# A change to a kernel

A Trainium2 kernel in raw Bass. Each change is traced through the code before it is run; then its result is given, and at the end why.

## The inputs

From the reference program:

~~~python
kernel_name = 'mk_prb_d2_jaxref_r8_f4cc2d'
~~~

The reference program's inputs, by name, type and shape:

~~~text
L0_attn_hidden_states: float32 [1, 1024, 512]
L0_attn_q_a_w: float32 [512, 192]
L0_attn_q_a_norm_w: float32 [192]
L0_attn_q_b_w: float32 [192, 6144]
L0_attn_kv_a_w: float32 [512, 128]
L0_attn_kv_a_norm_w: float32 [64]
L0_attn_kv_b_w: float32 [64, 8192]
L0_attn_o_w: float32 [4096, 512]
L0_attn_idx_wq_w: float32 [512, 2048]
L0_attn_idx_wk_w: float32 [512, 128]
L0_attn_idx_weights_w: float32 [512, 16]
L0_ffn_w1: float32 [1376, 512]
L0_ffn_w3: float32 [1376, 512]
L0_ffn_w2: float32 [512, 1376]
L0_ffn_lora_A1: float32 [16, 512]
L0_ffn_lora_B1: float32 [1376, 16]
L0_ffn_lora_A3: float32 [16, 512]
L0_ffn_lora_B3: float32 [1376, 16]
L0_ffn_lora_A2: float32 [16, 1376]
L0_ffn_lora_B2: float32 [512, 16]
L1_attn_Wq: float32 [512, 512]
L1_attn_Wkv: float32 [512, 256]
L1_attn_Wo: float32 [512, 512]
L1_attn_bo: float32 [512]
L1_ffn_inter_w: float32 [512, 2048]
L1_ffn_inter_b: float32 [2048]
L1_ffn_output_w: float32 [2048, 512]
L1_ffn_output_b: float32 [512]
~~~

## The kernel

This version passes the check below. Parts that the changes do not touch are left out, as marked.

~~~python
from contextlib import ExitStack
import numpy as np
import concourse.bass as bass
from concourse import mybir
F32 = mybir.dt.float32
F32R = mybir.dt.float32r
BF16 = mybir.dt.bfloat16
ALU = mybir.AluOpType
ACT = mybir.ActivationFunctionType
AX_X = mybir.AxisListType.X
P = 128
S = 1024
D = 512
ST = S // P
DT = D // P
HALF = 512
PAIR = 2 * P
EPS = 1e-5
H = 32
# ... lines 20 to 23 left out
IH, ID, TOPK = 16, 128, 128
LAT = QR + KVR + ROPE + ID + IH
C_KV, C_PE, C_IK, C_IW = QR, QR + KVR, QR + KVR + ROPE, QR + KVR + ROPE + ID
F0, R0 = 1376, 16
LORA_SCALE = 2.0
# ... lines 29 to 32 left out
START = 1
TAKEN = -3.0e38
MASK_OFF = [P * t * (t + 1) // 2 for t in range(ST + 1)]
def f32(ap):
    return ap.bitcast(F32)
class Ctx:
    finished = []
    def __init__(self, nc, stack):
        self.nc, self.stack, self.mine, self.sem_stack = nc, stack, [], ExitStack()
    def sb(self, name, shape, dt=F32):
        return self.stack.enter_context(self.nc.sbuf_tensor(name, shape, dt))
    def sem(self, name):
        s = self.sem_stack.enter_context(self.nc.semaphore(name))
        self.mine.append(s)
        return s
    def sems(self, name, n):
        return [self.sem(f"{name}{i}") for i in range(n)]
# ... lines 50 to 81 left out
EARLY_PAIRS = H // 4
def opening(nc, ce, ix, ps, ident, ident_d, strip, strip_d, x, x_dram, q_b_w, kv_b_w, o_w, wabs_d, wvo_d, idx, xnh, xnl,
            q_a_w, kv_a_w, wk_w, ww_w, qn_w, kvn_w, rope_t, xq, kh, kl, vst, ikh, ikl, aw, sg):
    NP = EARLY_PAIRS
    NS = 3
    NO = 4
    GR = 4
    NM = 2
    TURN = 5
    with ExitStack() as st:
# ... lines 92 to 131 left out
        with nc.Block() as block:
# ... lines 133 to 167 left out
            def _(pe):
# ... lines 169 to 187 left out
                def fold(j):
                    s = j % NS
                    pe.wait_ge(wT_done, START + 2 * j + 2)
                    if j:
                        pe.wait_ge(abs_done, START + j)
                        pe.wait_ge(vo_done, START + j)
                    for a in range(2):
                        for k in range(2):
                            at = (2 * k + a) * 64
                            pe.matmul(ps[:, bank_abs, at:at + 64], wTq[:, s, a, k * P:k * P + P],
                                      wTkv[:, s, 0, a * 64:a * 64 + 64], start=True, stop=True)
                    pe.wait_ge(wo_in[j % NO], START + 16 * (j // NO + 1))
                    for a in range(2):
                        ins = pe.matmul(ps[64 * a:64 * a + 64, bank_vo, :], wTkv[:, s, 1, a * 64:a * 64 + 64],
                                        wo[:, j % NO, a, :], start=True, stop=True)
                    ins.then_inc(folded, 1)
# ... lines 204 to 214 left out
                def turn(t):
                    if t == 0:
                        pe.wait_ge(tok_done, START + 1)
                    if t >= 2:
                        pe.wait_ge(lo_done, START + t - 1)
                    b = 4 + t % 2
                    pe.transpose(ps[:, b, 0:P], kc[:, t], ident[:, :])
                    pe.transpose(ps[:, b, P:2 * P], lat[:, t, C_IK:C_IK + ID], ident[:, :])
                    for k in range(2):
                        ins = pe.transpose(ps[:, b, (2 + k) * P:(3 + k) * P], ql[:, t, k * P:(k + 1) * P], ident[:, :])
                    ins.then_inc(turned, 1)
# ... lines 226 to 246 left out
            def _(act):
                def root(g):
                    act.wait_ge(var_done, START + g + 1)
                    mine = std[:, g * GR:g * GR + GR]
# ... lines 251 to 384 left out
            def _(pool):
# ... lines 386 to 397 left out
                pool.wait_ge(wh_done, START + 1)
                pool.tensor_tensor(wl[:, :, :], w[:, :, :], f32(wh[:, :, :]), ALU.subtract).then_inc(wl_done, 1)
                for j in range(1, NP):
                    copy_rotary(j)
                    if j in (3, 4):
                        pool.wait_ge(ix["wh_done"], START + j - 2)
                        pool.tensor_tensor(ix["wl"][:, j - 3], ix["w"][:, j - 3], f32(ix["wh"][:, j - 3]),
                                           ALU.subtract).then_inc(ix["wl_done"], 1)
def index_weights(cx, ce, wq_w):
    return dict(w=cx.sb("ix_w", [P, 2, DT, P]), wh=cx.sb("ix_wh", [P, 2, DT, P], F32R),
                wl=cx.sb("ix_wl", [P, 2, DT, P], F32R), raw_in=ce.sems("ix_raw_in", 2), wh_done=ce.sem("ix_wh_done"),
                wl_done=ce.sem("ix_wl_done"), projected=ce.sem("ix_projected"), w_v=wq_w.rearrange("(k p) (j a n) -> j p a k n", p=P, a=2, n=ID))
def index_queries(pe, ps, ix, xnh, xnl, a, piece):
    h, k = divmod(piece, DT)
    at = slice(max(h * HALF, P), (h + 1) * HALF)
    out = ps[:, 6:8, :].rearrange("p b n -> p (b n)")[:, at]
# ... lines 414 to 420 stand in the diff
        raw_in, wh_done, wl_done = ix["raw_in"], ix["wh_done"], ix["wl_done"]
        iqh = c.sb("ix_iqh", [P, 2, S], F32R)
        iql = c.sb("ix_iql", [P, 2, S], F32R)
        awc = c.sb("ix_awc", [P, 2, ST])
        sgc = c.sb("ix_sgc", [P, 2, ST])
        r = c.sb("ix_r", [P, 2, S])
        projected = ix["projected"]
        iqh_done, iql_done, wc_done, scored = (
            c.sem("ix_" + n) for n in ("iqh_done", "iql_done", "wc_done", "scored"))
        relu_done = c.sems("ix_relu_done", 2)
        added = c.sems("ix_added", 2)
        fq = c.sb("ix_fq", [P, 2, 2 * QKD])
        fkv = c.sb("ix_fkv", [P, NOPE + VD])
        fo = c.sb("ix_fo", [P, 2, D])
# ... lines 435 to 437 left out
        wvo = c.sb("ix_wvo", [P, D])
        fqkv_in, fo_in, f_turned, fT_done, folded, rot_done, abs_done, vo_done, abs_out, vo_out, rot_passed = (
            c.sem("ix_" + n) for n in ("fqkv_in", "fo_in", "f_turned", "fT_done", "folded", "rot_done", "abs_done",
# ... lines 441 to 444 left out
        NP = IH // 2
# ... lines 446 to 458 left out
        with nc.Block() as block:
            @block.sync
            def _(sp):
# ... lines 462 to 467 left out
                def store_fold(i):
                    sp.wait_ge(rot_done, START + i + 1)
                    sp.wait_ge(abs_done, START + i + 1)
                    sp.dma_start(wabs_d[i + LATE], wabs[:, :, :, :].rearrange("p k a n -> p (k a n)")).then_inc(
                        abs_out, 16)
                    sp.wait_ge(vo_done, START + i + 1)
                    sp.dma_start(wvo_d[i + LATE], wvo[:, :]).then_inc(vo_out, 16)
                load_fold(0)
                with sp.Fori(0, NP - 1) as i:
                    for a in range(2):
                        sp.wait_ge(wl_done, START + i * 2 + 2)
                        for k in range(DT):
                            sp.dma_start(w[:, a, k], w_v[i + 1][:, a, k]).then_inc(raw_in[a], 16)
                    sp.wait_ge(folded, START + i + 1)
# ... lines 482 to 487 stand in the diff
                for landed, count in ix["landed"]:
                    sp.wait_ge(landed, START + count)
            @block.gpsimd
            def _(pool):
                def copy_rotary(i):
                    pool.wait_ge(fqkv_in, START + i * 80 + 80)
                    pause(pool, abs_out, i * 16, rot_passed)
                    for k in range(2):
                        pair = fq[:, k].rearrange("p (a m) -> p a m", a=2)[:, :, NOPE:].rearrange(
                            "p a (n e) -> p a e n", e=2)
# ... lines 498 to 509 stand in the diff
                    if piece == 0:
                        pe.wait_ge(wl_done, START + n + 1)
                    index_queries(pe, ps, ix, xnh, xnl, a, piece)
                def turn_fold(i):
                    pe.wait_ge(fqkv_in, START + i * 80 + 80)
                    pe.wait_ge(abs_done, START + i)
                    pe.wait_ge(vo_done, START + i)
                    for a in range(2):
                        for k in range(2):
                            at = a * PAIR + k * P
                            pe.transpose(ps[:, 4, at:at + P], fq[:, k, a * QKD:a * QKD + NOPE], ident[:, :])
                    pe.transpose(ps[:, 5, 0:P], fkv[:, 0:NOPE], ident[:, :])
                    pe.transpose(ps[:, 5, P:2 * P], fkv[:, NOPE:], ident[:, :]).then_inc(f_turned, 1)
                def fold(i):
                    pe.wait_ge(fT_done, START + i + 1)
                    for a in range(2):
                        for k in range(2):
                            at = 2 * P + (2 * k + a) * 64
                            pe.matmul(ps[:, 5, at:at + 64], fTq[:, a, k * P:k * P + P], fTkv[:, 0, a * 64:a * 64 + 64],
                                      start=True, stop=True)
                    pe.wait_ge(fo_in, START + i * 16 + 16)
                    for a in range(2):
                        ins = pe.matmul(ps[64 * a:64 * a + 64, 4, :], fTkv[:, 1, a * 64:a * 64 + 64], fo[:, a, :],
                                        start=True, stop=True)
# ... lines 534 to 539 stand in the diff
                        pe.wait_ge(relu_done[u % 2], START + i * NU + u // 2)
                        at = slice(t * P, (t + 1) * P)
                        for j, (l, rr) in enumerate(((iqh, ikh), (iqh, ikl), (iql, ikh))):
                            for k0 in range(0, (t + 1) * P, HALF):
                                k1 = min(k0 + HALF, (t + 1) * P)
                                ins = pe.matmul(slots[u % 2][:, k0:k1], l[:, a, at], rr[:, k0:k1],
                                                start=j == 0, stop=j == 2, skip_group_check=True)
                        ins.then_inc(scored, 1)
                        for _ in range(PIECES[t] if more else 0):
                            project(i * 2 + a + 1, 1 - a, piece)
                            piece += 1
                        if (a, t) == (0, 3):
# ... lines 552 to 561 stand in the diff
                    act.wait_ge(raw_in[a], START + j * 64 + 64)
                    act.copy(wh[:, a], w[:, a]).then_inc(wh_done, 1)
                def split_iq(n, a):
                    act.wait_ge(projected, START + n + 1)
# ... lines 566 to 570 left out
                def take_fold(i):
                    act.wait_ge(folded, START + i + 1)
                    act.wait_ge(abs_out, START + i * 16)
                    act.wait_ge(vo_out, START + i * 16)
                    act.copy(wabs[:, :, :, 0:64], ps[:, 5, 2 * P:4 * P].rearrange(
                        "p (k a n) -> p k a n", k=2, a=2)).then_inc(abs_done, 1)
                    act.copy(wvo[:, :], ps[:, 4, :]).then_inc(vo_done, 1)
                def relus(i, a, more, last):
                    act.wait_ge(wc_done, START + i * 2 + a + 1)
                    for t in range(FIRST, ST):
                        if t == SPLIT_AT:
                            if more:
# ... lines 583 to 588 stand in the diff
                            take_fold(i)
                        u = a * NU + t - FIRST
                        act.wait_ge(scored, START + i * 2 * NU + u + 1)
# ... lines 592 to 595 left out
                def body(i, last):
                    relus(i, 0, True, last)
                    relus(i, 1, not last, last)
# ... lines 599 to 601 left out
            def _(dve):
                def split_iq(n, a):
                    dve.wait_ge(iqh_done, START + n + 1)
                    dve.tensor_tensor(iql[:, a, FIRST * P:], ps_iq[:, FIRST * P:], f32(iqh[:, a, FIRST * P:]),
                                      ALU.subtract).then_inc(iql_done, 1)
# ... lines 607 to 610 left out
                def adds(i, a, more):
                    dve.wait_ge(wc_done, START + i * 2 + a + 1)
                    for t in range(FIRST, ST):
                        if t == SPLIT_AT and more:
# ... lines 615 to 619 left out
                        acc = idx[:, MASK_OFF[t]:MASK_OFF[t] + W]
# ... lines 621 to 626 left out
                def body(i, last):
                    adds(i, 0, True)
                    adds(i, 1, not last)
                split_iq(0, 0)
                dve.tensor_copy(awc[:, 0, :], aw[:, :, 0])
# ... lines 632 to 645 stand in the diff
        w2f = c.sb(tag + "_w2f", [P, NC, D])
# ... lines 647 to 671 stand in the diff
            return t.rearrange("p (k n) -> p k n", k=DT)
        def late(k):
            if k == 0:
                return (wh[:, 2:4].rearrange("p a n -> p (a n)"), wl[:, 2:4].rearrange("p a n -> p (a n)"), wh[:, 0],
                        wl[:, 0])
            r, at = (k - 1) % 3, slice(k % 2 * D, (k % 2 + 1) * D)
            return xnh[:, r], xnl[:, r], xnh[:, 3, at], xnl[:, 3, at]
        c.begin()
        with nc.Block() as block:
# ... lines 681 to 718 stand in the diff
                    if u % 2 and u >= 7:
                        second((u - 3) // 2)
                second(NC - 1)
                sp.wait_ge(g_done, START + 2 * NC)
                sp.wait_ge(wl_done, START + NU)
                sp.wait_ge(folded2, START + NC)
                for t in range(ST):
                    sp.dma_start(x[:, t], x_dram[t * P:(t + 1) * P, :]).then_inc(x_in, 16)
# ... lines 727 to 751 stand in the diff
                    pe.wait_ge(a2_low, START + k + 1)
                    if k:
                        pe.wait_ge(w2f_done, START + k)
                    else:
                        pe.wait_ge(b2_low, START + 1)
                    for j in range(DT):
                        o = ps[0:n, 6, j * P:(j + 1) * P]
                        pe.matmul(o, split(w2r[:, k % 2])[:, j, 0:n], ident[:, :], start=True, stop=False,
                                  is_transpose=True, skip_group_check=True)
                        ins = pe.matmul(o, a2s[:, k % 2, 0:n], b2s[:, j * P:(j + 1) * P], start=False, stop=True,
                                        skip_group_check=True)
                    ins.then_inc(folded2, 1)
                def up(u):
                    k, m = divmod(u, 2)
                    n = size[k]
                    pe.wait_ge(wl_done, START + u + 1)
                    for half in range(2):
                        tok = slice(half * HALF, (half + 1) * HALF)
                        if u >= 2:
                            pe.wait_ge(h_done, START + 2 * (u - 2) + half + 1)
                        for j in range(DT):
                            at = slice(j * P, j * P + n)
                            ins = mm3(pe, ps[0:n, 2 * m + half, :], (wh[:, u % 4, at], wl[:, u % 4, at]),
                                      (xnh[:, j, tok], xnl[:, j, tok]), j == 0, j == DT - 1)
                        ins.then_inc(hidden, 1)
                        if half == 0 and m == 1:
                            fold2(k)
                def down(k):
                    n = size[k]
                    gh, gl, w2h, w2l = late(k)
                    pe.wait_ge(w2l_done, START + k + 1)
                    pe.wait_ge(gl_done, START + k + 1)
                    if k == 0:
                        pe.wait_ge(h_done, START + 2 * NU)
                        pe.wait_ge(w2f_done, START + NC)
                    for t in range(ST):
                        at = slice(t * P, (t + 1) * P)
                        ins = mm3(pe, ps[:, t, :], (gh[0:n, at], gl[0:n, at]), (w2h[0:n, :], w2l[0:n, :]), k == 0,
                                  k == NC - 1)
                        if k == NC - 1:
# ... lines 792 to 828 stand in the diff
                    if k >= 2:
                        act.wait_ge(folded2, START + k - 1)
                    act.copy(a2s[:, k % 2, 0:n], a2r[:, k % 2, 0:n]).then_inc(a2_high, 1)
                def bring(u):
                    n = size[u // 2]
                    act.wait_ge(folded, START + u + 1)
                    if u >= 4:
                        act.wait_ge(wl_done, START + u - 3)
                        act.wait_ge(hidden, START + 2 * (u - 3))
                    act.copy(split(wh[:, u % 4])[:, :, 0:n], bank(4 + u % 2)[:, :, 0:n]).then_inc(wh_done, 1)
                    act.copy(split(wf[:, u % 4])[:, :, 0:n], bank(4 + u % 2)[:, :, 0:n]).then_inc(wf_done, 1)
                def bring2(k):
                    n = size[k]
                    act.wait_ge(folded2, START + k + 1)
                    act.copy(w2f[0:n, k], ps[0:n, 6, :]).then_inc(w2f_done, 1)
                def activate(u):
                    k, m = divmod(u, 2)
                    n = size[k]
                    for half in range(2):
                        act.wait_ge(hidden, START + 2 * u + half + 1)
                        if m == 0:
                            act.activation(g[0:n, k, half * HALF:(half + 1) * HALF], ps[0:n, half, :], ACT.Silu).then_inc(
                                h_done, 1)
                        else:
                            if k:
                                act.wait_ge(g_done, START + 2 * (k - 1) + half + 1)
                            act.copy(h3[0:n, half], ps[0:n, 2 + half, :]).then_inc(h_done, 1)
                def highs(k):
                    n = size[k]
                    gh, gl, w2h, w2l = late(k)
                    if k == 0:
                        act.wait_ge(wl_done, START + NU)
                        act.wait_ge(hidden, START + 2 * (NU - 2))
                    elif k < 3:
                        act.wait_ge(hidden, START + 2 * NU)
                    else:
                        act.wait_ge(used, START + k - 1)
                    act.wait_ge(g_done, START + 2 * k + 2)
                    act.copy(gh[0:n, :], g[0:n, k]).then_inc(gh_done, 1)
                    if k == 0:
# ... lines 869 to 889 stand in the diff
                    if u + AHEAD < NU:
                        bring(u + AHEAD)
                    if u + AHEAD + 2 < NU:
                        bring_b(u + AHEAD + 2)
# ... lines 894 to 899 stand in the diff
                        bring2(u // 2)
                for k in range(1, NC):
                    highs(k)
            @block.gpsimd
            def _(pool):
                def low(u):
                    n = size[u // 2]
                    pool.wait_ge(wf_done, START + u + 1)
                    pool.wait_ge(wh_done, START + u + 1)
# ... lines 909 to 919 stand in the diff
                    pool.tensor_tensor(a2s[LOW, k % 2, 0:n], a2r[LOW, k % 2, 0:n], f32(a2s[LOW, k % 2, 0:n]),
                                       ALU.subtract).then_inc(a2_low, 1)
                    pool.wait_ge(a2_low, START + k + 1)
                def gate(k):
                    n = size[k]
                    for half in range(2):
                        mine = g[0:n, k, half * HALF:(half + 1) * HALF]
                        pool.wait_ge(h_done, START + 4 * k + 2 + half + 1)
                        pool.tensor_tensor(mine, mine, h3[0:n, half], ALU.mult).then_inc(g_done, 1)
                def lows(k):
                    n = size[k]
                    gh, gl, w2h, w2l = late(k)
                    pool.wait_ge(gh_done, START + k + 1)
# ... lines 933 to 957 stand in the diff
                    if u + AHEAD < NU:
                        low(u + AHEAD)
                        pool.wait_ge(wl_done, START + u + AHEAD + 1)
                    if u + AHEAD + 2 < NU:
# ... lines 962 to 967 stand in the diff
                        gate(u // 2)
                        pool.wait_ge(g_done, START + 2 * (u // 2) + 2)
                for k in range(1, NC):
                    lows(k)
            @block.vector
            def _(dve):
                beside(dve)
# ... lines 975 to 979 left out
def latent_attention(nc, tag, ps, maskb, scale, kh, kl, vst, qwork, ctx_d):
# ... lines 981 to 986 left out
    with ExitStack() as st:
# ... lines 988 to 1003 left out
        NSTEP = len(STEPS)
        AT = {14: (0, 1), 15: (2, 3), 16: (4,), 17: (5, 6), 18: (7,), 19: (8,), 20: (9, 10), 21: (11,)}
        sems = dict(scored=scored)
# ... lines 1007 to 1030 left out
        with nc.Block() as block:
            @block.tensor
            def _(pe):
# ... lines 1034 to 1046 left out
                def turn(i, v):
                    _, t, kind, w = unit(v % NU)
                    pe.wait_ge(norm_done, START + i * NU + v + 1)
                    for n, j0, m in chunks_of(v):
                        if v >= 2 or i > 0:
                            pe.wait_ge(pt_done[n % NT], START + (i * 2 + v // ST) * (CPH // NT) + n // NT)
                        for k in range(m):
                            ins = pe.transpose(ps[:, bank_t[n % NT], k * P:(k + 1) * P],
                                               p[kind][:, v // 2 % 2, (j0 + k) * P:(j0 + k + 1) * P],
                                               qwork["ident"][:, :])
                        ins.then_inc(turned, 1)
# ... lines 1058 to 1156 left out
            def _(pool):
                def normalise(i, v):
                    a, t, kind, w = unit(v % NU)
                    pool.wait_ge(inv_done, START + i * NU + v + 1)
                    mine = p[kind][:, v // 2 % 2, 0:w]
# ... lines 1162 to 1178 left out
def latent_queries(nc, ps, ident, xq, wabs_d, cos_d, sin_d, tables):
# ... lines 1180 to 1189 left out
    def make(c, sems):
# ... lines 1191 to 1197 left out
        raw_in, tab_in, wh_done, wl_done, q_mm, q_evac, add_done, qh_done, q_lo_done = (
# ... lines 1199 to 1207 left out
        def pe_piece(pe, pair, k):
# ... lines 1209 to 1216 left out
            for h, (left, right) in enumerate(parts):
                ins = pe.matmul(ps[:, bank_of(pair, k), :], left, right, start=h == 0, stop=h == len(parts) - 1,
                                skip_group_check=True)
# ... lines 1220 to 1246 left out
        def act_weights(act, pair, first=False):
# ... lines 1248 to 1303 left out
        q.update(ready=ready, pe=pe_hook, dve=dve_hook, act=act_hook, pool=pool_hook, sp=sp_hook, pe_first=pe_first,
                 dve_first=dve_first, act_first=act_first, pool_first=pool_first, sp_first=sp_first)
# ... lines 1306 to 1321 left out
def load_group(sp, qkd, qst, kst, q_in, k_in, g, at=slice(0, S)):
# ... lines 1323 to 1332 left out
def outputs_to_queries(nc, c, ps, ident, x, ctx_d, wvo_d, xnh, xnl, wq, wkv, qkd, v32, ctxn, raw, sums, qst, kst, q_in,
# ... lines 1334 to 1358 left out
    with ExitStack() as st:
# ... lines 1360 to 1374 left out
        cr, wr = four(ctxn, 0), four(ctxn, 2)
# ... lines 1376 to 1382 left out
        stored, w_in = c.sems("oq_stored", NT1), c.sems("oq_w_in", 2)
# ... lines 1384 to 1387 left out
        with nc.Block() as block:
# ... lines 1389 to 1448 left out
            def _(act):
                def root(g):
                    act.wait_ge(var_done, START + g + 1)
                    mine = std[:, 4 * g:4 * g + 4]
# ... lines 1453 to 1575 left out
            def _(pe):
                def turn(t):
                    pe.wait_ge(xn_done, START + t + 1)
                    for k in range(DT):
                        ins = pe.transpose(ps[:, t, k * P:(k + 1) * P], norm[t % 4][:, k * P:(k + 1) * P], ident[:, :])
                    ins.then_inc(turned, 1)
# ... lines 1582 to 1682 left out
def grouped_attention(nc, ps, ident, strip, qkd, raw_d, inv_d, v32, ctxn, qst, kst, q_in, k_in, rest, nmax, nT,
# ... lines 1684 to 1687 left out
    LEAD = 3
# ... lines 1689 to 1691 left out
    NSTEP = len(STEPS)
    UNITS = UNITS1
# ... lines 1694 to 1703 left out
    with ExitStack() as st:
# ... lines 1705 to 1707 left out
        raw, raw_out = rest["raw"], rest["raw_out"]
# ... lines 1709 to 1715 left out
        with nc.Block() as block:
# ... lines 1717 to 1749 left out
            def _(pe):
# ... lines 1751 to 1765 left out
                def turn(g):
                    pe.wait_ge(max_done, START + (g + 1) * UNITS)
                    if g > 0:
                        pe.wait_ge(exp_done[0], START + (g - 1) * NSTEP + NSTEP - LEAD + 1)
                    pe.transpose(ps[0:UNITS, 0, 0:P], nmax[:, g % 2], ident[:, :]).then_inc(turned, 1)
# ... lines 1771 to 1785 left out
                def weigh(g, s):
# ... lines 1787 to 1795 left out
                    for h in range(REP1):
                        ins = pe.matmul(ps[32 * h:32 * h + 32, 7, off:HALF], v32[:, j, g, :],
                                        pt[:, n % RING, h, off:HALF], start=j == 0, stop=j == half * 4 + 3,
                                        skip_group_check=True)
# ... lines 1800 to 1803 left out
                for g in range(G1):
                    done = lead
                    for s in range(NSTEP):
                        later = g + 1 if s < NSTEP - LEAD else g + 2
                        first = done if s < NSTEP - LEAD else done - UNITS
# ... lines 1809 to 1908 left out
def heads_and_ffn(nc, ps, xnh, xnl, x, ctxn, raw_d, inv_d, rest, wo, bo, w1, w2, b2_d, out_d, ahead):
    NC = F1 // P
    NK = NC + DT
    RW = 4
    with ExitStack() as st:
# ... lines 1914 to 1929 left out
        w1h_done, w1l_done, hidden, b1, b1_in = (ahead[n] for n in ("high", "low", "hidden", "b1", "b1_in"))
        w1_in, w2_in = ahead["in"] + c.sems("t_w1_in", 2), c.sems("t_w2_in", RW)
# ... lines 1932 to 1941 left out
        with nc.Block() as block:
            @block.sync
            def _(sp):
                def first(k):
                    if k >= RW + 2:
                        sp.wait_ge(w1l_done, START + k - RW + 1)
                    sp.dma_start(w1r[raw_slot(k)], w1_v[:, :, k * P:(k + 1) * P]).then_inc(w1_in[raw_slot(k)], 16)
# ... lines 1949 to 1970 left out
            def _(pe):
                def up(k):
                    pe.wait_ge(w1l_done, START + k + 1)
                    for half in range(1 if k == 1 else 0, 2):
                        tok = slice(half * HALF, (half + 1) * HALF)
                        if k >= 4:
                            pe.wait_ge(h_done, START + 2 * (k - 2) + half + 1)
                        for j in range(DT):
                            ins = mm3(pe, ps[:, bank(k, half), :], (w1h[k % RW][:, j], w1l[k % RW][:, j]),
                                      (xnh[:, j, tok], xnl[:, j, tok]), j == 0, j == DT - 1)
                        ins.then_inc(hidden, 1)
# ... lines 1982 to 2107 left out
def two_layers(nc, ins, consts, out):
    ident_d, strip_d, rope_d, cos_d, sin_d = consts
    scratch = lambda name, shape, dt=F32: nc.dram_tensor(name, shape, dt, kind="Internal").ap()
    wabs_d = scratch("wabs_d", (H // 2, P, 2 * PAIR))
    wvo_d = scratch("wvo_d", (H // 2, P, D))
# ... lines 2113 to 2116 left out
    I = lambda n: ins[n]
    with ExitStack() as top:
        c = Ctx(nc, top)
        ps = top.enter_context(nc.psum_tensor("ps", [P, 8, HALF], F32))
        ident = c.sb("ident", [P, P])
        strip = c.sb("strip", [P, S])
        x = c.sb("x", [P, ST, D])
        Ctx.finished = []
        with ExitStack() as layer0:
# ... lines 2126 to 2131 left out
            with ExitStack() as early:
                ce = Ctx(nc, early)
                xnh = ce.sb("xnh0", [P, DT, S], F32R)
                xnl = ce.sb("xnl0", [P, DT, S], F32R)
                idx = ce.sb("idx", [P, MASK_OFF[ST]])
# ... lines 2137 to 2142 stand in the diff
                    ikl = cx.sb("ikl", [P, S], F32R)
                    aw = cx.sb("aw", [P, ST, IH])
                    sg = cx.sb("sg", [P, ST, IH])
                    ix = index_weights(cx, ce, I("L0_attn_idx_wq_w"))
                    opening(nc, ce, ix, ps, ident, ident_d, strip, strip_d, x, x0_d, I("L0_attn_q_b_w"), I("L0_attn_kv_b_w"),
                            I("L0_attn_o_w"), wabs_d, wvo_d, idx, xnh, xnl, I("L0_attn_q_a_w"), I("L0_attn_kv_a_w"),
# ... lines 2149 to 2158 stand in the diff
            qwork = latent_queries(nc, ps, ident, xq, wabs_d, cos_d, sin_d, tables)
            latent_attention(nc, "a0", ps, maskb, QKD ** -0.5, kh, kl, vst, qwork, ctx0_d)
        with ExitStack() as layer1:
            c1 = Ctx(nc, layer1)
            xnh = c1.sb("xnh1", [P, DT, S], F32R)
            xnl = c1.sb("xnl1", [P, DT, S], F32R)
            ca = Ctx(nc, layer1)
            ctxn = ca.sb("ctxn", [P, DT, S])
            rest = dict(raw=ca.sb("raw", [P, 2, HALF]), csum=ca.sb("csum", [P, 2, 2, REP1 * HALF // P]),
                        sums=ca.sb("sums", [P, 2, S]))
            for name in ("inv_done", "norm_done", "inv_out"):
                rest[name] = ca.sem(name)
            for name in ("raw_out", "sum_in", "ctx_in", "scale_in"):
                rest[name] = ca.sems(name, 2)
            ahead = dict(r=ca.sb("ah_r", [P, 2, DT, P]), h=ca.sb("ah_h", [P, 2, DT, P], F32R),
                         l=ca.sb("ah_l", [P, 2, DT, P], F32R), high=ca.sem("ah_high"), low=ca.sem("ah_low"),
                         hidden=ca.sem("ah_hidden"),
                         b1=ca.sb("ah_b1", [P, F1 // P]), b1_in=ca.sem("ah_b1_in"))
            ahead["in"] = ca.sems("ah_in", 2)
            with ExitStack() as inner:
# ... lines 2179 to 2185 left out
                first = {n: ca.sem("ga_" + n) for n in ("scored", "max_done", "turned", "nt_done")}
# ... lines 2187 to 2203 left out
def constants():
    ident = np.eye(P, dtype=np.float32)
# ... lines 2206 to 2231 left out
~~~

## The check

Each version is built for the chip and then run in the instruction-level simulator with its race detector on. The run must end, and the outputs must be finite and agree with the reference within bounds. A version can fail by a data race, a semaphore race, a deadlock, NaN or inf, wrong values, a read of memory that it has not written, or a refusal by the build. The simulator fills memory that was never written with NaN and refuses most reads of bytes that still belong to an earlier tile. The race detector takes semaphore waits and drains, with what follows from them, as order. Queue order serves between TensorE's matmuls and transposes, except in the row-tile case below; on another engine it does not order a compute instruction's write after an earlier compute instruction's read, whatever the distance. It also counts as data races, when nothing orders them, two engines on one PSUM bank and 32-partition quadrant, reads included; two matmuls from different row tiles of one tiling mode into one bank and quadrant; and two Pool instructions in which different Q7 cores both read or both write the same 16 partitions, the cores being counted from each operand's start partition. A wait on an engine's compute instruction covers its earlier compute instructions. Most reads of SBUF or PSUM bytes last written under another tensor's name are refused, padding included.

## Change 1, to the kernel above

~~~diff
--- before.py
+++ after.py
@@ -414,7 +414,71 @@
     ins = mm3(pe, out, (ix["wh"][:, a, k], ix["wl"][:, a, k]), (xnh[:, k, at], xnl[:, k, at]), k == 0, k == DT - 1)
     if piece == 2 * DT - 1:
         ins.then_inc(ix["projected"], 1)
-def index_scores(nc, ps, xnh, xnl, ix, ikh, ikl, aw, sg, idx, ident, q_b_w, kv_b_w, o_w, wabs_d, wvo_d):
+F0_CHUNKS = -(-F0 // P)
+R3 = 96
+MID, LOW = slice(32, 64), slice(64, R3)
+COPIES = [slice(32 * r, 32 * r + R0) for r in range(3)]
+def f0_size(u):
+    return min(P, F0 - P * (u // 2))
+def f0_ahead(ce, x, w1, w3, A1, B1, A3, B3):
+    fz = dict(br=ce.sb("f0_br", [P, 4, R3]), a13s=ce.sb("f0_a13s", [R3, 2, D], F32R),
+              bs=ce.sb("f0_bs", [R3, 2, P], F32R), bf=ce.sb("f0_bf", [R3, P]), a13=x[0:R3, 4:6], early=x[:, 6:8],
+              w=(w1, w3), A=(A1, A3), B=(B1, B3))
+    for n in ("cleared", "a13_high", "a13_low", "b_turned", "b_high", "b_low", "folded"):
+        fz[n] = ce.sem("f0_" + n)
+    fz["a13_in"], fz["b_in"], fz["w_in"] = (ce.sems("f0_" + n, k) for n, k in (("a13_in", 2), ("b_in", 4), ("w_in", 4)))
+    return fz
+def f0_load_w(sp, fz, dst, u):
+    k, m = divmod(u, 2)
+    n = f0_size(u)
+    sp.dma_start(dst[0:n], fz["w"][m][k * P:k * P + n, :]).then_inc(fz["w_in"][u % 4], 16)
+def f0_load_b(sp, fz, u):
+    k, m = divmod(u, 2)
+    n = f0_size(u)
+    for r in COPIES:
+        sp.dma_start(fz["br"][0:n, u % 4, r], fz["B"][m][k * P:k * P + n, :]).then_inc(fz["b_in"][u % 4], 16)
+def f0_turn(pe, ps, ident, fz, u):
+    n = f0_size(u)
+    pe.wait_ge(fz["b_in"][u % 4], START + 48 * (u // 4 + 1))
+    if u:
+        pe.wait_ge(fz["b_high"], START + 2 * u)
+    pe.transpose(ps[0:R3, 7, 0:n], fz["br"][0:n, u % 4, :], ident[0:n, 0:n]).then_inc(fz["b_turned"], 1)
+def f0_bring_b(act, ps, fz, u):
+    n = f0_size(u)
+    act.wait_ge(fz["b_turned"], START + u + 1)
+    if u >= 2:
+        act.wait_ge(fz["folded"], START + u - 1)
+    act.mul(fz["bs"][:, u % 2, 0:n], ps[0:R3, 7, 0:n], LORA_SCALE).then_inc(fz["b_high"], 1)
+    if u:
+        act.wait_ge(fz["b_low"], START + u)
+    act.mul(fz["bf"][MID, 0:n], ps[MID, 7, 0:n], LORA_SCALE).then_inc(fz["b_high"], 1)
+def f0_low_b(pool, fz, u):
+    n = f0_size(u)
+    pool.wait_ge(fz["b_high"], START + 2 * u + 2)
+    mine = fz["bs"][MID, u % 2, 0:n]
+    pool.tensor_tensor(mine, fz["bf"][MID, 0:n], f32(mine), ALU.subtract).then_inc(fz["b_low"], 1)
+    pool.wait_ge(fz["b_low"], START + u + 1)
+def f0_high_a(act, fz, m):
+    act.wait_ge(fz["a13_in"][m], START + 48)
+    act.copy(fz["a13s"][:, m], fz["a13"][:, m]).then_inc(fz["a13_high"], 1)
+def f0_low_a(pool, fz, m):
+    pool.wait_ge(fz["a13_high"], START + m + 1)
+    pool.tensor_tensor(fz["a13s"][LOW, m], fz["a13"][LOW, m], f32(fz["a13s"][LOW, m]), ALU.subtract).then_inc(
+        fz["a13_low"], 1)
+    pool.wait_ge(fz["a13_low"], START + m + 1)
+def f0_fold(pe, ps, ident, fz, raw, u):
+    m, n = u % 2, f0_size(u)
+    pe.wait_ge(fz["w_in"][u % 4], START + 16 * (u // 4 + 1))
+    pe.wait_ge(fz["b_low"], START + u + 1)
+    for j in range(DT):
+        o = ps[:, 4 + u % 2, j * P:j * P + n]
+        pe.matmul(o, raw[0:n, j * P:(j + 1) * P], ident[0:n, 0:n], start=True, stop=False, is_transpose=True,
+                  skip_group_check=True)
+        ins = pe.matmul(o, fz["a13s"][:, m, j * P:(j + 1) * P], fz["bs"][:, u % 2, 0:n], start=False, stop=True,
+                        skip_group_check=True)
+    ins.then_inc(fz["folded"], 1)
+def index_scores(nc, ps, xnh, xnl, ix, ikh, ikl, aw, sg, idx, ident, q_b_w, kv_b_w, o_w, wabs_d, wvo_d,
+                 fz):
     with ExitStack() as st:
         c = Ctx(nc, st)
         w, wh, wl, w_v = ix["w"], ix["wh"], ix["wl"], ix["w_v"]
@@ -482,6 +546,16 @@
                     sp.wait_ge(rot_done, START + i + 1)
                     load_fold(i + 1)
                     store_fold(i)
+                sp.wait_ge(fz["cleared"], START + 2)
+                for u in range(2):
+                    f0_load_b(sp, fz, u)
+                for m in range(2):
+                    for r in COPIES:
+                        sp.dma_start(fz["a13"][r, m], fz["A"][m]).then_inc(fz["a13_in"][m], 16)
+                for u in range(2):
+                    f0_load_w(sp, fz, fz["early"][:, u], u)
+                for u in range(2, 4):
+                    f0_load_b(sp, fz, u)
                 store_fold(NP - 1)
                 sp.wait_ge(abs_out, START + 16 * NP)
                 sp.wait_ge(vo_out, START + 16 * NP)
@@ -498,12 +572,19 @@
                         pool.tensor_copy(wabs[:, k, :, 64:96], pair[:, :, 0, :])
                         ins = pool.tensor_copy(wabs[:, k, :, 96:128], pair[:, :, 1, :])
                     ins.then_inc(rot_done, 1)
+                pool.memset(fz["br"][:, :, :], 0.0).then_inc(fz["cleared"], 1)
+                pool.memset(fz["a13"], 0.0).then_inc(fz["cleared"], 1)
                 with pool.Fori(0, NP - 1) as i:
                     copy_rotary(i)
                     for a in range(2):
                         pool.wait_ge(wh_done, START + i * 2 + a + 3)
                         pool.tensor_tensor(wl[:, a], w[:, a], f32(wh[:, a]), ALU.subtract).then_inc(wl_done, 1)
                 copy_rotary(NP - 1)
+                pool.wait_ge(rot_done, START + NP)
+                for m in range(2):
+                    f0_low_a(pool, fz, m)
+                for u in range(2):
+                    f0_low_b(pool, fz, u)
             @block.tensor
             def _(pe):
                 def project(n, a, piece):
@@ -534,6 +615,8 @@
                     ins.then_inc(folded, 1)
                 def score(i, a, more):
                     pe.wait_ge(iql_done, START + i * 2 + a + 1)
+                    if not more:
+                        f0_turn(pe, ps, ident, fz, 0)
                     piece = 0
                     for t in range(FIRST, ST):
                         u = a * NU + t - FIRST
@@ -552,10 +635,17 @@
                             turn_fold(i)
                         if (a, t) == (1, 1):
                             fold(i)
+                        if not more and t == 5:
+                            f0_turn(pe, ps, ident, fz, 1)
                 def body(i, last):
                     score(i, 0, True)
                     score(i, 1, not last)
                 pairs(pe, body)
+                pe.wait_ge(abs_done, START + NP)
+                pe.wait_ge(vo_done, START + NP)
+                for u in range(2):
+                    pe.wait_ge(fz["a13_low"], START + u + 1)
+                    f0_fold(pe, ps, ident, fz, fz["early"][:, u], u)
             @block.scalar
             def _(act):
                 def split_w(j, a):
@@ -583,6 +673,10 @@
                                 split_iq(i * 2 + a + 1, 1 - a)
                             if not last:
                                 split_w(i + 1, a)
+                        if last and (a, t) in ((0, 3), (0, 4)):
+                            f0_high_a(act, fz, t - 3)
+                        if last and (a, t) in ((1, 3), (1, 7)):
+                            f0_bring_b(act, ps, fz, t // 7)
                         if (a, t) == (0, 5):
                             bring_fold(i)
                         if (a, t) == (1, 4):
@@ -632,14 +726,11 @@
                 dve.tensor_copy(sgc[:, 0, :], sg[:, :, 0]).then_inc(wc_done, 1)
                 pairs(dve, body)
         c.finish()
-def lora_ffn(nc, tag, ps, ident, xnh, xnl, x, x_dram, w1, w3, w2, A1, B1, A3, B3, A2, B2, beside):
-    NC = -(-F0 // P)
+def lora_ffn(nc, tag, ps, ident, xnh, xnl, x, x_dram, fz, w2, A2, B2, beside):
+    NC = F0_CHUNKS
     NU = 2 * NC
     size = [min(P, F0 - P * k) for k in range(NC)]
     AHEAD = 2
-    R3 = 96
-    MID, LOW = slice(32, 64), slice(64, R3)
-    COPIES = [slice(32 * r, 32 * r + R0) for r in range(3)]
     with ExitStack() as st:
         c = Ctx(nc, st)
         g = c.sb(tag + "_g", [P, NC, S])
@@ -647,25 +738,20 @@
         wr = c.sb(tag + "_wr", [P, 4, D])
         wh = c.sb(tag + "_wh", [P, 4, D], F32R)
         wl = c.sb(tag + "_wl", [P, 4, D], F32R)
-        a13s = c.sb(tag + "_a13s", [R3, 2, D], F32R)
         a2r = c.sb(tag + "_a2r", [R3, 2, P])
         a2s = c.sb(tag + "_a2s", [R3, 2, P], F32R)
         b2s = c.sb(tag + "_b2s", [R3, D], F32R)
-        br = c.sb(tag + "_br", [P, 4, R3])
-        bf = c.sb(tag + "_bf", [R3, P])
-        bs = c.sb(tag + "_bs", [R3, 2, P], F32R)
-        a13 = g[0:R3, NC - 1].rearrange("p (m n) -> p m n", m=2)
         b2 = g[:, NC - 2, 0:DT * R3].rearrange("p (k r) -> p k r", k=DT)
         b2f = g[0:R3, NC - 3, 0:D]
         wf, h3, w2r = x[:, 0:4], x[:, 4:6], x[:, 6:8]
-        names = ("zero", "a1_in", "a3_in", "b2_in", "a13_high", "a13_low", "b2_turned", "b2_high", "b2_low", "b_turned", "b_high",
-                 "b_low", "folded", "wf_done", "wh_done", "wl_done", "a2_high", "a2_low", "folded2", "w2f_done", "hidden",
+        names = ("zero", "b2_in", "b2_turned", "b2_high", "b2_low", "wf_done", "wh_done", "wl_done", "a2_high", "a2_low", "folded2", "w2f_done", "hidden",
                  "h_done", "g_done", "gh_done", "gl_done", "w2h_done", "w2l_done", "used", "summed", "x_in",
                  "x_done")
-        (zero, a1_in, a3_in, b2_in, a13_high, a13_low, b2_turned, b2_high, b2_low, b_turned, b_high, b_low, folded, wf_done,
-         wh_done, wl_done, a2_high, a2_low, folded2, w2f_done, hidden, h_done, g_done, gh_done, gl_done, w2h_done,
+        (zero, b2_in, b2_turned, b2_high, b2_low, wf_done, wh_done,
+         wl_done, a2_high, a2_low, folded2, w2f_done, hidden, h_done, g_done, gh_done, gl_done, w2h_done,
          w2l_done, used, summed, x_in, x_done) = (c.sem(f"{tag}_{n}") for n in names)
-        w_in, w2_in = c.sems(tag + "_w_in", 4), c.sems(tag + "_w2_in", 2)
+        w2_in = c.sems(tag + "_w2_in", 2)
+        folded = fz["folded"]
         def bank(b):
             return ps[:, b, :].rearrange("p (k n) -> p k n", k=DT)
         def split(t):
@@ -681,38 +767,29 @@
             @block.sync
             def _(sp):
                 def first_w(u):
-                    k, m = divmod(u, 2)
-                    at = slice(k * P, k * P + size[k])
                     if u >= 4:
                         sp.wait_ge(folded, START + u - 3)
-                    sp.dma_start(wr[0:size[k], u % 4], (w1, w3)[m][at, :]).then_inc(w_in[u % 4], 16)
-                def first_b(u):
-                    k, m = divmod(u, 2)
-                    at = slice(k * P, k * P + size[k])
-                    for r in COPIES:
-                        sp.dma_start(br[0:size[k], u % 4, r], (B1, B3)[m][at, :]).then_inc(w_in[u % 4], 16)
+                    f0_load_w(sp, fz, wr[:, u % 4], u)
                 def first(u):
                     first_w(u)
-                    first_b(u)
+                    f0_load_b(sp, fz, u)
                 def second(k):
                     at = slice(k * P, k * P + size[k])
-                    if k >= 2:
+                    if k < 2:
+                        sp.wait_ge(folded, START + k + 1)
+                    else:
                         sp.wait_ge(folded2, START + k - 1)
                         sp.wait_ge(a2_low, START + k - 1)
                     sp.dma_start(split(w2r[:, k % 2])[:, :, 0:size[k]],
                                  w2.rearrange("(j p) n -> p j n", p=P)[:, :, at]).then_inc(w2_in[k % 2], 16)
                     for r in COPIES:
                         sp.dma_start(a2r[r, k % 2, 0:size[k]], A2[:, at]).then_inc(w2_in[k % 2], 16)
-                first_w(0)
-                sp.wait_ge(zero, START + 1)
-                first_b(0)
-                first(1)
-                first(2)
-                sp.wait_ge(zero, START + 4)
+                first_w(2)
+                first_w(3)
+                sp.wait_ge(zero, START + 2)
                 for r in COPIES:
                     sp.dma_start(b2[:, :, r], B2.rearrange("(k p) r -> p k r", p=P)).then_inc(b2_in, 16)
                 second(0)
-                first(3)
                 second(1)
                 for u in range(4, NU):
                     first(u)
@@ -727,25 +804,11 @@
             @block.tensor
             def _(pe):
                 def turn(u):
-                    n = size[u // 2]
-                    pe.wait_ge(w_in[u % 4], START + 64 * (u // 4 + 1))
-                    if u:
-                        pe.wait_ge(b_high, START + 2 * u)
-                    pe.transpose(ps[0:R3, 7, 0:n], br[0:n, u % 4, :], ident[0:n, 0:n]).then_inc(b_turned, 1)
+                    f0_turn(pe, ps, ident, fz, u)
                 def fold(u):
-                    k, m = divmod(u, 2)
-                    n = size[k]
-                    if u >= 2:
-                        pe.wait_ge(wf_done, START + u - 1)
-                        pe.wait_ge(wh_done, START + u - 1)
-                    pe.wait_ge(b_low, START + u + 1)
-                    for j in range(DT):
-                        o = ps[:, 4 + u % 2, j * P:j * P + n]
-                        pe.matmul(o, wr[0:n, u % 4, j * P:(j + 1) * P], ident[0:n, 0:n], start=True, stop=False,
-                                  is_transpose=True, skip_group_check=True)
-                        ins = pe.matmul(o, a13s[:, m, j * P:(j + 1) * P], bs[:, u % 2, 0:n], start=False, stop=True,
-                                        skip_group_check=True)
-                    ins.then_inc(folded, 1)
+                    pe.wait_ge(wf_done, START + u - 1)
+                    pe.wait_ge(wh_done, START + u - 1)
+                    f0_fold(pe, ps, ident, fz, wr[:, u % 4], u)
                 def fold2(k):
                     n = size[k]
                     pe.wait_ge(w2_in[k % 2], START + 64 * (k // 2 + 1))
@@ -792,37 +855,28 @@
                             ins.then_inc(summed, 1)
                     if k < NC - 1:
                         ins.then_inc(used, 1)
-                turn(0)
-                turn(1)
-                pe.wait_ge(a13_low, START + 1)
-                fold(0)
                 turn(2)
-                pe.wait_ge(a13_low, START + 2)
-                fold(1)
-                pe.wait_ge(b2_in, START + 48)
-                for j in range(DT):
-                    ins = pe.transpose(ps[0:R3, 6, j * P:(j + 1) * P], b2[:, j, :], ident[:, :])
-                ins.then_inc(b2_turned, 1)
                 turn(3)
                 for u in range(NU):
                     if u + AHEAD < NU:
                         fold(u + AHEAD)
+                    if u == 0:
+                        up(0)
                     if u + AHEAD + 2 < NU:
                         turn(u + AHEAD + 2)
-                    up(u)
+                    if u == 0:
+                        pe.wait_ge(b2_in, START + 48)
+                        for j in range(DT):
+                            ins = pe.transpose(ps[0:R3, 6, j * P:(j + 1) * P], b2[:, j, :], ident[:, :])
+                        ins.then_inc(b2_turned, 1)
+                    else:
+                        up(u)
                 for k in range(NC):
                     down(k)
             @block.scalar
             def _(act):
                 def bring_b(u):
-                    n = size[u // 2]
-                    act.wait_ge(b_turned, START + u + 1)
-                    if u >= 2:
-                        act.wait_ge(folded, START + u - 1)
-                    act.mul(bs[:, u % 2, 0:n], ps[0:R3, 7, 0:n], LORA_SCALE).then_inc(b_high, 1)
-                    if u:
-                        act.wait_ge(b_low, START + u)
-                    act.mul(bf[MID, 0:n], ps[MID, 7, 0:n], LORA_SCALE).then_inc(b_high, 1)
+                    f0_bring_b(act, ps, fz, u)
                 def bring_a2(k):
                     n = size[k]
                     act.wait_ge(w2_in[k % 2], START + 64 * (k // 2 + 1))
@@ -869,21 +923,9 @@
                         act.wait_ge(hidden, START + 2 * (NU - 1))
                     act.wait_ge(w2f_done, START + k + 1)
                     act.copy(w2h[0:n, :], w2f[0:n, k]).then_inc(w2h_done, 1)
-                act.wait_ge(zero, START + 2)
-                for m, (A, landed) in enumerate(((A1, a1_in), (A3, a3_in))):
-                    for r in COPIES:
-                        act.dma_start(a13[r, m], A).then_inc(landed, 16)
-                bring_b(0)
-                for m, landed in enumerate((a1_in, a3_in)):
-                    act.wait_ge(landed, START + 48)
-                    act.copy(a13s[:, m], a13[:, m]).then_inc(a13_high, 1)
-                bring_b(1)
+                bring_b(2)
                 bring(0)
-                bring_b(2)
                 bring(1)
-                act.wait_ge(b2_turned, START + 1)
-                act.mul(b2s[:, :], ps[0:R3, 6, :], LORA_SCALE).then_inc(b2_high, 1)
-                act.mul(b2f[MID, :], ps[MID, 6, :], LORA_SCALE).then_inc(b2_high, 1)
                 bring_b(3)
                 bring_a2(0)
                 for u in range(NU):
@@ -894,6 +936,10 @@
                     if u % 2 == 0 and u // 2 + 1 < NC:
                         bring_a2(u // 2 + 1)
                     activate(u)
+                    if u == 0:
+                        act.wait_ge(b2_turned, START + 1)
+                        act.mul(b2s[:, :], ps[0:R3, 6, :], LORA_SCALE).then_inc(b2_high, 1)
+                        act.mul(b2f[MID, :], ps[MID, 6, :], LORA_SCALE).then_inc(b2_high, 1)
                     if u == NU - 2:
                         highs(0)
                     if u % 2:
@@ -909,11 +955,7 @@
                     pool.tensor_tensor(split(wl[:, u % 4])[:, :, 0:n], split(wf[:, u % 4])[:, :, 0:n],
                                        split(f32(wh[:, u % 4]))[:, :, 0:n], ALU.subtract).then_inc(wl_done, 1)
                 def low_b(u):
-                    n = size[u // 2]
-                    pool.wait_ge(b_high, START + 2 * u + 2)
-                    pool.tensor_tensor(bs[MID, u % 2, 0:n], bf[MID, 0:n], f32(bs[MID, u % 2, 0:n]),
-                                       ALU.subtract).then_inc(b_low, 1)
-                    pool.wait_ge(b_low, START + u + 1)
+                    f0_low_b(pool, fz, u)
                 def low_a2(k):
                     n = size[k]
                     pool.wait_ge(a2_high, START + k + 1)
@@ -933,25 +975,14 @@
                     pool.tensor_tensor(gl[0:n, :], g[0:n, k], f32(gh[0:n, :]), ALU.subtract).then_inc(gl_done, 1)
                     pool.wait_ge(w2h_done, START + k + 1)
                     pool.tensor_tensor(w2l[0:n, :], w2f[0:n, k], f32(w2h[0:n, :]), ALU.subtract).then_inc(w2l_done, 1)
-                pool.memset(br[:, :, :], 0.0).then_inc(zero, 1)
-                pool.memset(a13, 0.0).then_inc(zero, 1)
                 pool.memset(g[:, NC - 2, 0:DT * R3], 0.0).then_inc(zero, 1)
                 pool.memset(a2r[:, :, :], 0.0).then_inc(zero, 1)
-                pool.wait_ge(zero, START + 4)
-                low_b(0)
-                for m in range(2):
-                    pool.wait_ge(a13_high, START + m + 1)
-                    pool.tensor_tensor(a13s[LOW, m], a13[LOW, m], f32(a13s[LOW, m]), ALU.subtract).then_inc(a13_low, 1)
-                    pool.wait_ge(a13_low, START + m + 1)
-                low_b(1)
+                pool.wait_ge(zero, START + 2)
+                low_b(2)
                 low(0)
                 pool.wait_ge(wl_done, START + 1)
-                low_b(2)
                 low(1)
                 pool.wait_ge(wl_done, START + 2)
-                pool.wait_ge(b2_high, START + 2)
-                pool.tensor_tensor(b2s[MID], b2f[MID], f32(b2s[MID]), ALU.subtract).then_inc(b2_low, 1)
-                pool.wait_ge(b2_low, START + 1)
                 low_b(3)
                 low_a2(0)
                 for u in range(NU):
@@ -962,6 +993,10 @@
                         low_b(u + AHEAD + 2)
                     if u % 2 == 0 and u // 2 + 1 < NC:
                         low_a2(u // 2 + 1)
+                    if u == 0:
+                        pool.wait_ge(b2_high, START + 2)
+                        pool.tensor_tensor(b2s[MID], b2f[MID], f32(b2s[MID]), ALU.subtract).then_inc(b2_low, 1)
+                        pool.wait_ge(b2_low, START + 1)
                     if u == NU - 1:
                         lows(0)
                     if u % 2:
@@ -2137,6 +2172,8 @@
                 top8 = ce.sb("top8", [P, 16])
                 found, top_passed = ce.sem("top_step"), ce.sem("top_passed")
                 x0_d = I("L0_attn_hidden_states").rearrange("b s d -> (b s) d")
+                fz = f0_ahead(ce, x, I("L0_ffn_w1"), I("L0_ffn_w3"), I("L0_ffn_lora_A1"), I("L0_ffn_lora_B1"),
+                              I("L0_ffn_lora_A3"), I("L0_ffn_lora_B3"))
                 with ExitStack() as index:
                     cx = Ctx(nc, index)
                     ikh = cx.sb("ikh", [P, S], F32R)
@@ -2149,10 +2186,8 @@
                             I("L0_attn_idx_wk_w"), I("L0_attn_idx_weights_w"), I("L0_attn_q_a_norm_w"),
                             I("L0_attn_kv_a_norm_w"), rope_d, xq, kh, kl, vst, ikh, ikl, aw, sg)
                     index_scores(nc, ps, xnh, xnl, ix, ikh, ikl, aw, sg, idx, ident, I("L0_attn_q_b_w"), I("L0_attn_kv_b_w"),
-                                 I("L0_attn_o_w"), wabs_d, wvo_d)
-                lora_ffn(nc, "f0", ps, ident, xnh, xnl, x, x0_d, I("L0_ffn_w1"), I("L0_ffn_w3"), I("L0_ffn_w2"),
-                         I("L0_ffn_lora_A1"), I("L0_ffn_lora_B1"), I("L0_ffn_lora_A3"), I("L0_ffn_lora_B3"),
-                         I("L0_ffn_lora_A2"), I("L0_ffn_lora_B2"),
+                                 I("L0_attn_o_w"), wabs_d, wvo_d, fz)
+                lora_ffn(nc, "f0", ps, ident, xnh, xnl, x, x0_d, fz, I("L0_ffn_w2"), I("L0_ffn_lora_A2"), I("L0_ffn_lora_B2"),
                          lambda dve: top_keys(dve, (found, top8, top_passed), idx, maskb, strip))
                 ce.finish()
             tables = (c0.sb("cosT", [P, S]), c0.sb("sinT", [P, S]))
~~~

### Trace

1. Hunks in order.
- New globals `F0_CHUNKS`, `R3`, `MID`, `LOW`, `COPIES` and the `f0_*` helpers. `f0_ahead` makes `br`, `a13s`, `bs`, `bf` and 17 semaphores in `ce`, and aliases `a13 = x[0:96, 4:6]`, `early = x[:, 6:8]`.
- `index_scores`, SP: loads of B (u=0..3), A, and w (u=0,1) before `store_fold(NP - 1)`.
- Pool: two memsets (`cleared`) first; `f0_low_a` and `f0_low_b` last.
- PE: `f0_turn` 0 and 1 (bank 7) in the last a=1 half; `f0_fold` 0 and 1 (banks 4, 5) at the end.
- ACT: `f0_high_a` at (0,3) and (0,4), `f0_bring_b` at (1,3) and (1,7).
- `lora_ffn`: signature, buffers and semaphores removed; SP starts at `first_w(2)`; PE, ACT and Pool prologues start at u=2; the b2 work moves into u=0.
- Call sites: `fz` is created before `opening` and passed to both functions.

2. Names and setup. Are the new semaphores initialised? They are `ce` semaphores created before `opening`, exactly where `index_weights(cx, ce, ...)` makes its own. The `begin` call for `ce` is not printed. Names such as `f0_b_in0`, `f0_folded` do not meet the remaining `f0_` names in `lora_ffn`. The call passes `fz, w2, A2, B2, beside` in the new order.

3. Space. The new tensors take 1536 + 4096 + 1024 + 512 = 7168 bytes per partition. In `lora_ffn` they replace equal ones. In `opening` and `index_scores` they are extra, and many allocations there are left out, so the total cannot be formed. Nor can the total of semaphores be formed, with the 17 new ones.

4. Does anything else use `x` in `index_scores`? It receives no `x`; `opening` has ended its block. The memset of `x[0:96, 4:6]` and the DMA into `x[:, 6:8]` have no partner in the block. The A DMAs follow `sp.wait_ge(fz["cleared"], START + 2)`, and there are two increments. The copy of 96 rows sees zeros in rows 16–31, 48–63 and 80–95, written under the name `x`. The `br` gap columns are likewise zeroed before the loads that `b_in` reports, so PE inherits that order.

5. Bank 7 during scoring. `index_queries` writes banks 6 and 7; could `f0_turn(0)` meet an iq reader? It stands after `pe.wait_ge(iql_done, START + i * 2 + a + 1)`, with i=NP-1, a=1, count 2NP. DVE's subtraction for n=2NP-1 is done, and it waited `iqh_done`, so ACT's read is done too. With `more` False there is no further `project`, because `PIECES[t] if more else 0` gives none. Bank 7 is free. `f0_turn(1)` at t=5 waits `b_high` START+2, both muls of u=0.

6. Progress in the last trip. SP's last loop trip needs `folded`, `rot_done` and `abs_done` of pair NP-2 only, so the f0 loads do not depend on the last pair. ACT (0,3) waits `a13_in` START+48, three DMAs. ACT (1,3) waits `b_turned` START+1, issued before any a=1 scoring. PE then scores to t=5 and turns u=1; ACT at (1,7) waits `b_turned` START+2, then `b_low` START+1. Does Pool reach `f0_low_b(0)`? It needs `rot_done` NP, both `a13_high`, and `b_high` START+2, all earlier in ACT's order. Then `b_low` START+1 releases ACT, `b_high` reaches START+4, and `f0_low_b(1)` runs. No cycle arises here.

7. Banks 4 and 5. `take_fold` reads bank 5 into `wabs` and bank 4 into `wvo`. PE waits both `abs_done` and `vo_done` at START+NP before `f0_fold(0)`. These are the last readers of each bank. `f0_fold(u)` then waits `w_in[u]` START+16, `b_low` u+1 and `a13_low` u+1. The results stay in banks 4 and 5 until `bring(0)` and `bring(1)`; fold(2) and fold(3) keep `wf_done`/`wh_done` START+u-1, giving 1 and 2.

8. Pool core splits. Low-half operands start at partition 64 or 32, so different cores touch the same 16 partitions as in operations starting at 0. Before the first one stands `pool.wait_ge(rot_done, START + NP)`; each helper ends in a wait on its own count. In `lora_ffn`, `pool.wait_ge(zero, START + 2)` precedes `low_b(2)`. The moved `b2s` subtraction follows `low_a2(1)`, which ends in an `a2_low` wait, and is itself followed by `b2_low`. This is closed on both sides.

9. SP in `lora_ffn`. `wr` slots 2 and 3 are fresh for u=2,3; u=4 and 5 use fresh slots 0 and 1; u=6 waits `folded` START+3, which is fold(2). For `br`, u=4 overwrites slot 0 after `folded` START+1, after turn(0). Counts: `b_in[0]` reaches 96 and turn(4) asks 48*2; `w_in[0]` reaches 32 and fold(4) asks 16*2. Slots 2 and 3 had their B loads in the earlier block, on persistent `br`; turn(2) waits START+48. At most one load's increments are pending per semaphore, since each reload follows a fold that followed the turn. `second(0)` and `second(1)` overwrite `early` after folds 0 and 1, by `folded` START+k+1.

10. Start of the lora loop. PE: turn(2) (`b_high` 4, already reached), turn(3) (6), fold(2) (`b_low` 3), up(0) (`wl_done` 1), turn(4) (`b_high` 8), b2 transposes. ACT: bring_b(2), bring(0), bring(1), bring_b(3), bring_a2(0), bring(2) (`folded` 3), bring_b(4) (`b_turned` 5), bring_a2(1), activate(0), b2 muls. Pool: low_b(2), low(0), low(1), low_b(3), low_a2(0), low(2), low_b(4), low_a2(1), b2s. Could ACT's wait for turn(4) loop back? turn(4) follows up(0), which needs only low(0), and `b_high` 8 from bring_b(3). `first(4)` on SP waits only `folded` 1. The order unwinds.

11. b2 users. PE u=1: fold(3) `b_low` 4, turn(5) `b_high` 10, up(1), then `fold2(0)` with `b2_low` START+1. That count follows `b2_high` 2, so ACT has left bank 6 before `fold2` writes it. `b2f` lies in `g` chunk 8 and `b2` in chunk 9; activations there come at u=16 and 18, after ACT's own `b2_turned` wait, and `b2f`'s Pool read precedes `fold2(0)`, long before. A middle trip u=8: fold(10), turn(12), up(8), unchanged. Last: n = 1376 - 1280 = 96 for u=20, 21, matching `f0_size`. A last case is `h3` over the old `a13`: its readers ended in the earlier block.

12. Leftover names. Printed uses of `w_in`, `b_high`, `bs`, `a13s` in `lora_ffn` are all replaced; `folded` is rebound from `fz`; `LOW` and `MID` resolve to the globals.

13. Weighing. No printed line yields a race, a cycle or a changed value. The riskiest new access is the transpose into bank 7 during scoring, closed by `pe.wait_ge(iql_done, START + i * 2 + a + 1)`. What remains is 7168 bytes and 17 semaphores of growth beside unseen allocations in `opening`. The forecast is a pass, with a build refusal for space as the main alternative.

Verdict before the run: it passes the check (chance of passing: 80 in 100).

### Result

The version passed the check. It also gave the right result on a Trainium2 chip.

## Why change 1 passed

A near version failed with a data race:

~~~text
RaceCondition: Serialization hazard (Pool instruction with Q7 core 4 reading SBUF partitions 64-79 then Pool instruction with Q7 core 0 reading SBUF partitions 64-79): the earlier instruction is Pool instruction #88 and engine Pool is only synchronized with Pool instructions through #84 when the current instruction issues; two Q7 cores both reading, or both writing, the same 16 SBUF partitions at the same time can corrupt data and hang the Pool engine (seen on trn2 hardware). Make the Pool engine wait for the earlier instruction's completion before it issues the current one.
Earlier instruction:
[cut]
~~~

From that version to this one:

~~~diff
--- before.py
+++ after.py
@@ -581,4 +581,5 @@
                         pool.tensor_tensor(wl[:, a], w[:, a], f32(wh[:, a]), ALU.subtract).then_inc(wl_done, 1)
                 copy_rotary(NP - 1)
+                pool.wait_ge(rot_done, START + NP)
                 for m in range(2):
                     f0_low_a(pool, fz, m)
~~~

The easiest break is on Pool, where work on all partitions hands over to work that starts at partition 64. `copy_rotary(NP - 1)` ends in `tensor_copy` instructions on operands that start at partition 0, so core 4 reads partitions 64-79. Next comes `f0_low_a(pool, fz, 0)`, whose operands are `fz["a13"][LOW, m]` and `fz["a13s"][LOW, m]`. `LOW` starts at 64, so core 0 reads those same partitions.

`f0_low_a` itself waits only on `a13_high`, an ACT count, which says nothing about the last Pool copies. The line that holds is `pool.wait_ge(rot_done, START + NP)`. `rot_done` rises once per `copy_rotary` call, on its last copy, so `START + NP` means the NP-th call has completed, with its earlier copies.

The near version differs only by lacking that line. Its message names core 4 then core 0 reading partitions 64-79, with Pool synchronized through #84 while the earlier instruction is #88. The gap fits the four `tensor_copy` instructions of one call. The pair is likely the last copy and the first `f0_low_a`; the text naming the instructions is cut.

The rule comes from the message and the check's statement. Later partition-offset Pool work in `index_scores` and `lora_ffn` is fenced by each helper's closing wait, and in `lora_ffn` also by `pool.wait_ge(zero, START + 2)`, by the `b2_low` wait behind the `b2s` subtraction, and by the waits on `wl_done` and `g_done` that follow the work starting at partition 0.

The trace in hindsight. The forecast was right. Step 8 decided it: it names the core split and the `rot_done` wait, though step 13 ranked bank 7 as riskier.

Step 6 is false twice. "needs `folded`, `rot_done` and `abs_done` of pair NP-2 only": that trip also waits on `wl_done`, START + 2NP - 2, and on `vo_done` through `store_fold`, and `load_fold` is not printed. "all earlier in ACT's order": `rot_done` is incremented by Pool's own copies, not by ACT. Step 7 places the `a13_low` wait inside `f0_fold`; it stands before the call, in the PE code of `index_scores`. Step 11 puts `fold2(0)` after `up(1)`; it is issued inside `up(1)`, between its two halves. None of these changes the outcome.

Step 3 left the space and semaphore totals open because allocations are left out, and step 2 left the `begin` call for `ce` unseen. The pass settles all three.

To carry over. When Pool work on operands starting at partition 32 or 64 is placed behind Pool work starting at partition 0, check for a Pool wait on the completion count of the earlier instruction or of a later Pool compute instruction, or for an explicit drain; a wait on another engine's count that follows from none of these does not cover the earlier instruction.
